# A change to a kernel

A Trainium2 kernel in raw Bass. Each change is traced through the code before it is run; then its result is given, and at the end why.

## The inputs

From the reference program:

~~~python
kernel_name = 'mk_adaln_d2_jaxref_r8_8c9f8e'
~~~

The reference program's inputs, by name, type and shape:

~~~text
L0_attn_x: float32 [8, 512, 128]
L0_attn_Wc_down: float32 [128, 64]
L0_attn_Wq_up: float32 [64, 128]
L0_attn_Wkv_up: float32 [64, 16]
L0_attn_Wc_proj: float32 [128, 128]
L0_ffn_Wr: float32 [128, 8]
L0_ffn_W1: float32 [8, 128, 512]
L0_ffn_b1: float32 [8, 512]
L0_ffn_W2: float32 [8, 512, 128]
L0_ffn_b2: float32 [8, 128]
L0_c: float32 [8, 128]
L0_wmod: float32 [128, 768]
L1_attn_W_qkv: float32 [128, 384]
L1_attn_ln_gamma: float32 [8]
L1_attn_ln_beta: float32 [8]
L1_attn_W_proj: float32 [128, 128]
L1_attn_b_proj: float32 [128]
L1_ffn_W_r: float32 [128, 128]
L1_ffn_W_k: float32 [128, 128]
L1_ffn_W_v: float32 [128, 128]
L1_ffn_mu_r: float32 [128]
L1_ffn_mu_k: float32 [128]
L1_c: float32 [8, 128]
L1_wmod: float32 [128, 768]
~~~

## The kernel

This version passes the check below. Parts that the changes do not touch are left out, as marked.

~~~python
from contextlib import ExitStack
import concourse.bass as bass
from concourse import mybir
F32 = mybir.dt.float32
BF16 = mybir.dt.bfloat16
I32 = mybir.dt.int32
ALU = mybir.AluOpType
ACT = mybir.ActivationFunctionType
AX_X = mybir.AxisListType.X
P = 128
NB, T, D = 8, 512, 128
NT = T // P
NTILE = NB * NT
NH, DH = 16, 8
LAT = 64
NE, DI = 8, 512
# ... lines 17 to 22 left out
PARTS = 3
NPR = PARTS * PARTS * DH
KM = NPR + PARTS
QW = 32
KF = P - QW + 1
QB = 3
NSTEP = 10
STEPS = [(g, i) for g in range(NT) for i in range(g + 1)]
W1WIN = 64
DIGITS = 15
UNROLL = 5
NCH = 6
NQB = T // QW
NHG = NH * QW // P
def max_groups():
    out = []
    for j in range(NQB):
        per = min(512 // (QW * (j + 1)), NHG)
        out += [(j, list(range(c, min(c + per, NHG)))) for c in range(0, NHG, per)]
    return out
GROUPS = max_groups()
NGRP = len(GROUPS)
HEAD_STEPS, BODY_STEPS = 2, 7
SLOTS = 4
# ... lines 47 to 53 stand in the diff
    n = (HEAD_STEPS + BODY_STEPS) * SLOTS - MX_REST
    acc = 0
    for k, c in enumerate(cost):
        s, x = divmod(min(int(acc / sum(cost) * n), n - 1), SLOTS)
        if s < HEAD_STEPS:
            out[NSTEP - HEAD_STEPS + s, x].append((2, k))
        else:
            out[s - HEAD_STEPS, x].append((1, k))
        acc += c
    return out
PLACES = spread_groups()
CHUNKS = [[k for x in range(SLOTS) for k in PLACES[s, x]] for s in range(NSTEP)]
class Shared:
    pass
class Misc:
    def __init__(self, order, banks):
        self.banks = banks
        self.index = {u: k for k, u in enumerate(order)}
    def __contains__(self, u):
        return u in self.index
    def bank(self, u):
# ... lines 75 to 118 left out
def program(nc, ctx, ins, out):
    def sb(name, shape, dt=F32):
        return ctx.enter_context(nc.sbuf_tensor(name, shape, dt))
    def sem(name):
        return ctx.enter_context(nc.semaphore(name))
# ... lines 124 to 127 left out
    def sb0(name, shape, dt=F32):
        return a0.enter_context(nc.sbuf_tensor(name, shape, dt))
    def dram(name, shape, dt):
        return nc.dram_tensor(name, shape, dt, kind="Internal").ap()
    d_q = [dram(f"d_q{i}", [PARTS, DH, NH, T], BF16) for i in range(2)]
    d_k = [dram(f"d_k{i}", [PARTS, DH, T], BF16) for i in range(2)]
    d_m = [dram(f"d_m{i}", [PARTS, NH, T], BF16) for i in range(2)]
    d_y = [dram(f"d_y{i}", [NH, DH + 1, T], F32) for i in range(2)]
    d_r = [dram(f"d_r{i}", [NH, T], F32) for i in range(2)]
# ... lines 137 to 149 left out
    modT = sb("modT", [P, 2, NCH, NB])
    modR = sb("modR", [NB, 2, NCH * D])
    zrow = sb("zrow", [P, D])
    biti = sb("biti", [P, DIGITS + 1, 3], I32)
    bitf = sb("bitf", [P, DIGITS])
    WT = sb("WT", [P, 3, D])
    GG = sb("GG", [P, NB, D])
    WPG = sb("WPG", [P, NB, D])
    WVG = sb("WVG", [P, NB, D])
    BPG = sb("BPG", [P, NB, D])
    m1 = sb("m1", [P, 2])
    gmean = sb("gmean", [P, 2 * NH])
    w_qkv = sb("w_qkv", [P, 3 * D])
    w_proj = sb("w_proj", [P, D])
    b_proj = sb("b_proj", [P, D])
    w_cm = sb("w_cm", [P, 3, D])
    mu = sb("mu", [P, 2])
    gamma = sb("gamma", [P, 1])
    beta = sb("beta", [P, 1])
    SC = sbm("SC", [P, NE, NTILE])
    w1 = sbm("w1", [P, NE, DI])
# ... lines 171 to 177 stand in the diff
    siluT = sb0("siluT", [P, 2, NB])
    wmod = sb0("wmod", [P, 2, NCH * D])
    gtmp = sb0("gtmp", [NB, 2, 2, D])
    w_down = sb0("w_down", [P, LAT])
    w_q = sb0("w_q", [LAT, D])
    w_kv = sb0("w_kv", [LAT, 2 * DH])
    w_cp = sb0("w_cp", [P, D])
    w_r = sb0("w_r", [P, NE])
    Q = [sb0(f"Q{i}", [P, NH, T], BF16) for i in range(QB)]
    K = [sb0(f"K{i}", [P, T], BF16) for i in range(QB)]
    VE = [sb0(f"VE{i}", [P, NT, 32]) for i in range(QB)]
    PR = [sb0(f"PR{i}", [P, 4, 512]) for i in range(2)]
    MX = [sb0(f"MX{i}", [P, 64]) for i in range(2)]
    stat = sb0("stat", [P, NT, 6])
    mv = [sb0(f"mv{i}", [P, NT, 2]) for i in range(2)]
    ve = sb0("ve", [P, NT])
    rs = [sb0(f"rs{i}", [P, NT]) for i in range(2)]
    xn = sb0("xn", [P, NT, D])
    hT = sb0("hT", [P, T])
    downT = sb0("downT", [LAT, P])
    w_fold = sb0("w_fold", [P, D + 2 * DH])
    qs = sb0("qs", [P, PARTS, T], BF16)
    qr = sb0("qr", [P, T])
    ks = sb0("ks", [P, PARTS, P], BF16)
    kr = sb0("kr", [P, P])
    ms = sb0("ms", [64, PARTS, P], BF16)
    mr = sb0("mr", [64, P])
    ysb = [sb0(f"ysb{i}", [P, 512]) for i in range(2)]
    yt = sb0("yt", [P, T])
    lc = sb0("lc", [P, NH * T // P])
    rc = sb0("rc", [P, NH * T // P])
    rl = sb0("rl", [P, T])
    yn = sb0("yn", [P, T])
    wg = sb0("wg", [P, D])
    cb = [sb0(f"cb{i}", [P, 3, D]) for i in range(2)]
    stat2 = sb0("stat2", [P, NT, 6])
    mv2 = sb0("mv2", [P, NT, 2])
    ve2 = sb0("ve2", [P, NT])
    rs2 = sb0("rs2", [P, NT])
    xn2 = sb0("xn2", [P, NT, D])
    tab = sb0("tab", [P, NT, ROW])
    h2T = sb0("h2T", [P, T])
    lgm = sb0("lgm", [P, NT])
    lge = sb0("lge", [P, NT, NE])
    lgx = sb0("lgx", [P, NT, NE])
    lgs = sb0("lgs", [P, NT])
    lgr = sb0("lgr", [P, NT])
    s_x = [sem("x_loaded0"), sem("x_loaded1"), sem("x_loaded_rest")]
# ... lines 226 to 231 stand in the diff
    s_downT, s_downT_cp, s_fold, s_fold_cp = (sem("w_down_transposed"), sem("w_down_copied"), sem("w_folded"),
                                              sem("w_fold_copied"))
    s_mod_e, s_silu, s_modps, s_modR = sem("mod_exp"), sem("silu_ready"), sem("mod_ps_full"), sem("mod_rows_done")
    names = ["sT_full", "exp_done", "pv_done", "mx_full", "red_done", "misc_full", "misc_free",
             "mv_rdy", "xn_rdy", "q1_rdy", "q2_rdy", "q3_rdy", "k1_rdy", "k2_rdy", "k3_rdy",
             "m_rdy", "y_ev", "rc_rdy", "yn_rdy", "wg_rdy", "mv2_rdy", "xn2_rdy", "h2_rdy", "lgx_rdy", "tab_rdy"]
    S = {n: sem("a0_" + n) for n in names}
    dnames = ["q_st0", "q_st1", "k_st0", "k_st1", "q_in0", "q_in1", "m_st", "m_in0", "m_in1", "y_st0", "y_st1",
              "yt_in", "lc_in", "r_st", "rl_in", "h_st", "tab_st", "cb_st", "cb_in0", "cb_in1"]
    DS = {n: sem("a0_" + n) for n in dnames}
    s_dve, s_pool = sem("dve_chain"), sem("pool_chain")
    tl_pe, tl_dve, tl_rs = sem("a0_last_pe"), sem("a0_last_dve"), sem("a0_last_rstd")
    tab7 = BPG[:, :, :].rearrange("p b d -> p (b d)")[:, 0:NT * ROW].rearrange("p (i f) -> p i f", f=ROW)
    SCh = WPG[:, 0:2, :].rearrange("p h (e x) -> p h e x", x=P // NE)
    hT7 = GG[:, 0:NT, :].rearrange("p i d -> p (i d)")
    upper, upm, group = WVG[:, 0, :], WVG[:, 1, :], WVG[:, 2, :]
    yrows = xn
    first_weights = [(cT[:, 0, :], ins["L0_c"].rearrange("b d -> d b")), (cT[:, 1, :], ins["L1_c"].rearrange("b d -> d b")),
                     (wmod[:, 0, :], ins["L0_wmod"])]
    qkv_weights = [(w_down[:, :], ins["L0_attn_Wc_down"]), (w_q[:, :], ins["L0_attn_Wq_up"]),
                   (w_kv[:, :], ins["L0_attn_Wkv_up"])]
    other_weights = [(wmod[:, 1, :], ins["L1_wmod"]), (w_cp[:, :], ins["L0_attn_Wc_proj"]), (w_r[:, :], ins["L0_ffn_Wr"])]
    def per_head(name):
        return bass.AP(ins[name].tensor, 0, [[0, NH], [1, DH], [1, 1]])
    late_weights = [
        (w_qkv[:, :], ins["L1_attn_W_qkv"]), (w_proj[:, :], ins["L1_attn_W_proj"]),
        (b_proj[:, :], bass.AP(ins["L1_attn_b_proj"].tensor, 0, [[0, P], [1, D]])),
# ... lines 259 to 275 left out
    def bc(ap, shape):
        return ap.to_broadcast(shape)
    def tensor_part(pe):
# ... lines 279 to 307 left out
        def scores_T(b, s, half):
# ... lines 309 to 316 left out
            q_, k_ = Q[b % QB], K[b % QB]
            for c in range(2):
                j = 2 * half + c
                for kt in range(NT):
                    o = QW * kt
                    out_ = ps_s[half][o:o + QW, 512 * c:512 * c + 512]
                    if i == g and kt > j:
                        last = nc.tensor.matmul(out_, maskT[:, QW:2 * QW], bc(identb[:, 0:1], [P, 512]),
                                                start=True, stop=True, tile_position=(0, o))
                    else:
                        r = P if i == g and kt == j else KF
                        last = nc.tensor.matmul(out_, k_[0:r, P * i + o:P * i + o + QW],
                                                q_[0:r, :, P * g + QW * j:P * g + QW * j + QW],
                                                start=True, stop=True, tile_position=(0, o))
            last.then_inc(S["sT_full"], 1)
        def values(t, part):
# ... lines 333 to 341 left out
            for j in range(4):
                last = nc.tensor.matmul(ps_y[32 * j:32 * j + 32, :], VE[b % QB][:, i, :], PR[t % 2][:, j, :],
                                        start=(i == 0), stop=(i == g), tile_position=(0, 32 * j))
            last.then_inc(S["pv_done"], 1)
        def maxima(n, groups):
            for o, k in groups:
                b = n + o
                if not 0 <= b < NB:
                    continue
                j, cs = GROUPS[k]
                G = NGRP * b + k
                w = QW * (j + 1)
                if k == 0:
                    pe.wait_ge(DS[f"q_in{b % 2}"], QIN * (b // 2 + 1))
                    if b < QB:
                        pe.wait_ge(s_kc[b], 32)
                if G == 0:
                    pe.wait_ge(s_mq, 1)
                acquire(("max", G))
                mx = ring[R0.place["max", G]]
                for x, c in enumerate(cs):
# ... lines 363 to 370 stand in the diff
                    o = QW * hh
                    last = nc.tensor.matmul(diag[o:o + QW], identb[:, o:o + QW],
                                            bc(maskQ[:, :].unsqueeze(1), [P, len(cs), QW]), start=False, stop=True,
                                            tile_position=(0, o), skip_group_check=True)
                last.then_inc(S["mx_full"], 1)
        def misc(kind, b):
            acquire((kind, b))
            m = ring[R0.place[kind, b]]
            if kind == "hT":
                pe.wait_ge(S["xn_rdy"], b + 1)
                for i in range(NT):
                    last = nc.tensor.transpose(m[:, P * i:P * i + P], xn[:, i, :], ident[:, :])
            elif kind == "q":
                last = nc.tensor.matmul(m[:, :], w_fold[:, 0:D], hT[:, :], start=True, stop=True)
            elif kind == "k":
                pe.wait_ge(S["misc_free"], M0.full(("hT", b)))
                if b == 0:
                    pe.wait_ge(s_fold_cp, 1)
                for i in range(NT):
                    last = nc.tensor.matmul(m[32 * i:32 * i + DH, 0:P], w_fold[:, D:D + DH], hT[:, P * i:P * i + P],
                                            start=True, stop=True, tile_position=(0, 32 * i))
# ... lines 392 to 479 left out
    def scalar_part(act):
# ... lines 481 to 488 left out
        def misc(kind, b):
# ... lines 490 to 496 left out
            elif kind == "q":
                full((kind, b))
                if b >= 1:
                    act.wait_ge(DS[f"q_st{(b - 1) % 2}"], 16 * PARTS * ((b - 1) // 2 + 1))
# ... lines 501 to 518 left out
                act.wait_ge(tl_pe, Y - 2 - NT * LB + 1)
            elif Y >= 2:
                act.wait_ge(DS[f"y_st{Y % 2}"], 64 * (Y // 2))
            nc.scalar.activation(ysb[Y % 2][:, :], ps_y[:, :], ACT.Copy).then_inc(S["y_ev"], 1)
        for n in range(-LEAD, NB + TAIL):
            for s in range(NSTEP):
                t = NSTEP * n + s
                if 0 <= n < NB:
                    for half in range(2):
                        act.wait_ge(S["sT_full"], 2 * t + half + 1)
                        if t >= 2:
                            act.wait_ge(S["pv_done"], t - 1)
                        by_head = PR[t % 2][:, :, :].rearrange("p a (l q) -> p (a l) q", q=P)
                        by_head = by_head[:, :, 2 * QW * half:2 * QW * half + 2 * QW]
                        nc.scalar.activation(by_head.rearrange("p h (c x) -> p c h x", x=QW),
                                             ps_s[half][:, :].rearrange("p (c h x) -> p c h x", c=2, x=QW), ACT.Exp,
                                             scale=DH ** -0.5).then_inc(S["exp_done"], 1)
                if 0 <= t - 1 < NSTEP * NB:
                    b, ps = divmod(t - 1, NSTEP)
                    g, i = STEPS[ps]
                    if g == i:
# ... lines 540 to 545 stand in the diff
                    nc.scalar.activation(lgx[:, :, :], lge[:, :, :], ACT.Exp).then_inc(S["lgx_rdy"], 1)
        for (lo, hi), done in zip(TILES, (10, 15)):
            act.wait_ge(tl_dve, done)
            nc.scalar.activation(lgx[:, lo:hi, :], lge[:, lo:hi, :], ACT.Exp).then_inc(S["lgx_rdy"], 1)
        barrier(act, 1)
# ... lines 551 to 556 stand in the diff
            nc.vector.memset(v[:, :, :], 0.0)
        lk(nc.vector.memset(VE[0][:, :, :], 0.0))
        for v in VE:
            nc.vector.memset(v[:, :, DH:DH + 1], 1.0)
        dve.wait_ge(s_mod_e, 1)
        lk(nc.vector.tensor_scalar_add(sT_e[:, :, :], sT_e[:, :, :], 1.0))
        lk(nc.vector.reciprocal(siluT[:, :, :], sT_e[:, :, :]))
        nc.vector.tensor_tensor(siluT[:, :, :], siluT[:, :, :], cT[:, :, :], ALU.mult).then_inc(s_silu, 1)
        def modulation_columns():
            dve.wait_ge(s_modps, 1)
            lk(nc.vector.tensor_copy(modT[:, 0, 0:2, :].rearrange("p c b -> p (c b)"), ps_y[:, 0:2 * NB]))
            nc.vector.tensor_scalar_add(modT[:, 0, 1, :], modT[:, 0, 1, :], 1.0).then_inc(s_modT, 1)
        def block_mask():
            dve.wait_ge(s_eye, 1)
            for o in range(0, P, QW):
                last = nc.vector.tensor_copy(maskQ[o:o + QW, :], maskT[o:o + QW, o:o + QW])
            last.then_inc(s_mq, 1)
        def modulation_rows():
            dve.wait_ge(s_modps, 2)
            lk(nc.vector.tensor_copy(modT[:, 1, :, :].rearrange("p c b -> p (c b)"), ps_y[:, 2 * NB:(2 + NCH) * NB]))
# ... lines 577 to 601 left out
        def misc(kind, b):
# ... lines 603 to 614 left out
            elif kind == "v":
                full((kind, b))
                nc.vector.tensor_copy(VE[b % QB][:, :, 0:DH],
                                      m[:, 0:NT * DH].rearrange("p (i d) -> p i d", d=DH)).then_inc(S["misc_free"], 1)
            elif kind == "m":
                full((kind, b))
                if b >= 1:
                    dve.wait_ge(DS["m_st"], 16 * PARTS * b)
# ... lines 623 to 631 left out
            elif kind == "lg":
# ... lines 633 to 637 left out
                nc.vector.tensor_tensor(lge[:, :, :], lg, bc(lgm[:, :].unsqueeze(2), [P, NT, NE]),
# ... lines 639 to 643 left out
        def gates(b, lo, hi, out_):
# ... lines 645 to 649 left out
            lk(nc.vector.tensor_tensor(out_[:, lo:hi, D:ROW], lgx[:, lo:hi, :],
                                       bc(lgr[:, lo:hi].unsqueeze(2), [P, hi - lo, NE]), ALU.mult))
# ... lines 652 to 665 left out
        def last_rows(g, bank_, done):
# ... lines 667 to 670 left out
            nc.vector.tensor_tensor(yrows[:, g, :].rearrange("p (j l d) -> p l j d", j=4, l=4), v4[:, :, :, 0:DH],
                                    bc(r4.unsqueeze(3), [P, 4, 4, DH]), ALU.mult).then_inc(tl_dve, 1)
# ... lines 673 to 692 left out
        def last_logits(k, bank_, done):
# ... lines 694 to 699 left out
            nc.vector.tensor_tensor(lge[:, lo:hi, :], lg, bc(lgm[:, lo:hi].unsqueeze(2), [P, hi - lo, NE]),
                                    ALU.subtract).then_inc(tl_dve, 1)
        def last_gates(k):
            lo, hi = TILES[k]
            gates(LB, lo, hi, tab7).then_inc(tl_dve, 1)
        for n in range(-LEAD, NB + TAIL):
            for s in range(NSTEP):
                for o, k in CHUNKS[s]:
                    b = n + o
                    if 0 <= b < NB:
                        j, cs = GROUPS[k]
                        G = NGRP * b + k
                        w = QW * (j + 1)
                        dve.wait_ge(S["mx_full"], G + 1)
                        if k == 0 and b >= 2:
                            dve.wait_ge(S["misc_full"], M0.full(("m", b - 2)))
                        c = NHG * j + cs[0]
                        nc.vector.tensor_reduce(MX[b % 2][:, c:c + len(cs)],
                                                ring[R0.place["max", G]][:, 0:len(cs) * w].rearrange("p (x w) -> p x w", w=w),
                                                AX_X, ALU.max).then_inc(S["red_done"], 1)
                b = n + 2 if n == -LEAD and s == 0 else n + 3
                if 0 <= b < NB and (s == 8 or b == 0):
# ... lines 722 to 727 stand in the diff
                    dve.wait_ge(S["misc_free"], M0.full(("pj", b)))
                    if b >= 1:
                        dve.wait_ge(S["xn2_rdy"], b)
                    norm_stats(X[:, NT * b:NT * b + NT, :], stat2, mv2, S["mv2_rdy"])
                b = n - 1
                if 0 <= b < LB and s == 1:
                    dve.wait_ge(DS[f"cb_in{b % 2}"], 16 * (b // 2 + 1))
                    nc.vector.tensor_tensor(wg[:, :], cb[b % 2][:, 0, :], w_cp[:, :], ALU.mult).then_inc(S["wg_rdy"], 1)
                if 0 <= b < LB and s == 3:
                    dve.wait_ge(DS["lc_in"], 16 * (b + 1))
                    if b >= 1:
                        dve.wait_ge(DS["r_st"], 16 * b)
                    nc.vector.reciprocal(rc[:, :], lc[:, :]).then_inc(S["rc_rdy"], 1)
                for kind, b in misc_at(n, s):
                    misc(kind, b)
                if n == LB and s in (2, 4, 7):
                    last_rows((2, 4, 7).index(s), ring[0], (2, 4, 7).index(s) + 1)
                if n == LB and s == 5:
                    gates(LB - 2, 0, NT, tab).then_inc(S["tab_rdy"], 1)
                if n == LB and s == 6:
                    b = LB - 1
# ... lines 749 to 757 left out
                    dve.wait_ge(DS["tab_st"], 16 * b)
                    dve.wait_ge(S["misc_full"], M0.full(("h2", b - 1)))
                    shifted(b, 0, NT, tab).then_inc(S["h2_rdy"], 1)
                if n == LB and s == 8:
                    last_copy(hT, ring[1], 0, 4)
                if n == LB and s == 9:
                    dve.wait_ge(S["h2_rdy"], LB)
                    last_add(0, ring[0], 5)
                if n == NB and s == 0:
                    gates(LB - 1, 0, NT, tab).then_inc(S["tab_rdy"], 1)
                    last_h(0)
                    last_rows(3, ring[2], 6)
                    dve.wait_ge(S["misc_full"], M0.full(("lg", LB - 1)))
                    last_copy(hT7, ring[1], 0, 7)
                    last_copy(hT, ring[2], 1, 8)
                    last_logits(0, ring[0], 9)
                    last_add(1, ring[2], 10)
                    last_gates(0)
                    last_h(1)
                    last_copy(hT7, ring[2], 1, 11)
                    last_logits(1, ring[2], 12)
# ... lines 779 to 784 stand in the diff
                    gates(b, 0, NT, tab).then_inc(S["tab_rdy"], 1)
        barrier(dve, 1)
    def gpsimd_part(pool):
        def lk(ins):
            link(pool, s_pool, ins)
        lk(nc.gpsimd.memset(ident[:, :], 0.0))
        lk(nc.gpsimd.affine_select(out=ident[:, :], in_=ident[:, :], compare_op=ALU.not_equal, fill=1.0, base=0,
                                   pattern=[[-1, P]], channel_multiplier=1))
        lk(nc.gpsimd.memset(identb[:, :], 0.0))
        lk(nc.gpsimd.affine_select(out=identb[:, :], in_=identb[:, :], compare_op=ALU.not_equal, fill=1.0, base=0,
                                   pattern=[[-1, P]], channel_multiplier=1))
        lk(nc.gpsimd.memset(maskT[:, :], 0.0))
        lk(nc.gpsimd.affine_select(out=maskT[:, :], in_=maskT[:, :], compare_op=ALU.is_ge, fill=-BIG, base=0,
                                   pattern=[[-1, P]], channel_multiplier=1))
        lk(nc.gpsimd.memset(KC[:, :], 0.0))
        lk(nc.gpsimd.affine_select(out=KC[:, :].rearrange("r (a x) -> r a x", x=QW),
                                   in_=KC[:, :].rearrange("r (a x) -> r a x", x=QW), compare_op=ALU.not_equal, fill=-BIG,
                                   base=NPR + 1 - KF, pattern=[[0, NQB], [-1, QW]], channel_multiplier=1))
        lk(nc.gpsimd.memset(KC[0:PARTS, :], -1.0))
# ... lines 804 to 810 stand in the diff
                last = nc.gpsimd.tensor_scalar(dst[:, i, :], src[:, i, :], m_[:, i, 0:1], r_[:, i:i + 1],
                                               ALU.subtract, ALU.mult)
            last.then_inc(rdy, 1)
        def router_tables():
            nc.gpsimd.memset(biti[:, DIGITS, :], 0)
            for r in range(DIGITS):
                place = 1 << (2 * (DIGITS - 1 - r))
                for k in range(3):
                    nc.gpsimd.memset(biti[:, r, k:k + 1], (k + 1) * place)
                nc.gpsimd.memset(bitf[:, r:r + 1], float(place))
            lk(nc.gpsimd.memset(upper, 1.0))
            lk(nc.gpsimd.affine_select(out=upper, in_=upper, compare_op=ALU.is_ge, fill=0.0, base=-1,
                                       pattern=[[1, P]], channel_multiplier=-1))
            lk(nc.gpsimd.memset(upm, 0.0))
            lk(nc.gpsimd.affine_select(out=upm, in_=upm, compare_op=ALU.is_ge, fill=-1.0, base=-1,
                                       pattern=[[1, P]], channel_multiplier=-1))
            lk(nc.gpsimd.memset(group, 1.0))
            NG = P // NE
            gv = group.rearrange("p (a b) -> p a b", b=NG)
            lk(nc.gpsimd.affine_select(out=gv, in_=gv, compare_op=ALU.is_ge, fill=0.0, base=0,
                                       pattern=[[-NG, NE], [0, NG]], channel_multiplier=1))
            lk(nc.gpsimd.affine_select(out=gv, in_=gv, compare_op=ALU.is_ge, fill=0.0, base=NG - 1,
                                       pattern=[[NG, NE], [0, NG]], channel_multiplier=-1))
        for n in range(-LEAD, NB + TAIL):
            for s in range(NSTEP):
                b = n + 2 if n == -LEAD and s == 0 else n + 3
                if 0 <= b < NB and (s == 8 or b == 0):
                    pool.wait_ge(S["mv_rdy"], b + 1)
                    lk(nc.gpsimd.tensor_scalar(ve[:, :], mv[b % 2][:, :, 1], EPS, None, ALU.add))
                    lk(nc.gpsimd.tensor_tensor(rs[b % 2][:, :], ve[:, :], neghalf[:, :], ALU.pow))
                    if b >= 1:
                        pool.wait_ge(S["misc_full"], M0.full(("hT", b - 1)))
                    norm_apply(xn, X[:, NT * b:NT * b + NT, :], mv[b % 2], rs[b % 2], S["xn_rdy"])
                    if b == 0:
                        lk(nc.gpsimd.memset(onehot[:, :, :], 0.0))
                        lk(nc.gpsimd.affine_select(out=onehot[:, :, :], in_=onehot[:, :, :], compare_op=ALU.not_equal, fill=1.0,
                                                   base=0, pattern=[[-1, NB], [0, P]], channel_multiplier=1))
                b = n + 2
                if 0 <= b < NB and s == 1:
                    pool.wait_ge(S["k2_rdy"], b + 1)
                    nc.gpsimd.tensor_tensor(ks[:, 2, :], kr[:, :], ks[:, 1, :], ALU.subtract).then_inc(S["k3_rdy"], 1)
                if 0 <= b < NB and s == 2:
                    pool.wait_ge(S["q2_rdy"], b + 1)
                    nc.gpsimd.tensor_tensor(qs[:, 2, :], qr[:, :], qs[:, 1, :], ALU.subtract).then_inc(S["q3_rdy"], 1)
                b = n - 2
                if 0 <= b < LB - 1 and s == 0:
                    pool.wait_ge(S["mv2_rdy"], b + 1)
                    lk(nc.gpsimd.tensor_scalar(ve2[:, :], mv2[:, :, 1], EPS, None, ALU.add))
                    lk(nc.gpsimd.tensor_tensor(rs2[:, :], ve2[:, :], neghalf[:, :], ALU.pow))
                    if b >= 1:
                        pool.wait_ge(S["h2_rdy"], b)
                    norm_apply(xn2, X[:, NT * b:NT * b + NT, :], mv2, rs2, S["xn2_rdy"])
                if 0 <= b < LB - 1 and s == 3:
                    pool.wait_ge(S["xn2_rdy"], b + 1)
                    pool.wait_ge(DS[f"cb_in{b % 2}"], 16 * (b // 2 + 1))
                    if b >= 1:
                        pool.wait_ge(DS["tab_st"], 16 * b)
                        pool.wait_ge(S["misc_full"], M0.full(("h2", b - 1)))
                    h = tab[:, :, 0:D]
                    lk(nc.gpsimd.tensor_tensor(h, xn2[:, :, :], bc(cb[b % 2][:, 2:3, :], [P, NT, D]), ALU.mult))
                    nc.gpsimd.tensor_tensor(h, h, bc(cb[b % 2][:, 1:2, :], [P, NT, D]),
                                            ALU.add).then_inc(S["h2_rdy"], 1)
                b = n - 1
                if 0 <= b < LB and s == 6:
                    pool.wait_ge(DS["yt_in"], 16 * (b + 1))
                    pool.wait_ge(DS["rl_in"], 16 * (b + 1))
                    if b >= 1:
                        pool.wait_ge(S["misc_full"], M0.full(("pj", b - 1)))
# ... lines 879 to 890 left out
    def sync_part(sp):
# ... lines 892 to 911 left out
        for n in range(-LEAD, NB + TAIL):
            for s in range(NSTEP):
# ... lines 914 to 919 left out
                b = n - 1
                if 0 <= b < LB and s == 0:
                    for par in range(2):
                        sp.wait_ge(DS[f"y_st{par}"], 64 * 2 * (b + 1))
                    if b >= 1:
                        sp.wait_ge(S["rc_rdy"], b)
                        sp.wait_ge(S["yn_rdy"], b)
                    y = d_y[b % 2]
                    sp.dma_start(lc[:, :], bass.AP(y.tensor, DH * T, [[(DH + 1) * T, NH], [64, T // 64], [1, 64]])
                                 ).then_inc(DS["lc_in"], 16)
                    sp.dma_start(yt[:, :], bass.AP(y.tensor, 0, [[(DH + 1) * T, NH], [T, DH], [1, T]])
                                 ).then_inc(DS["yt_in"], 16)
                if 0 <= b < LB and s == 4:
                    sp.wait_ge(S["rc_rdy"], b + 1)
                    if b >= 2:
                        sp.wait_ge(DS["rl_in"], 16 * (b - 1))
                    r = d_r[b % 2]
                    sp.dma_start(r.rearrange("h (a q) -> (h a) q", q=64), rc[:, :]).then_inc(DS["r_st"], 16)
                    sp.wait_ge(DS["r_st"], 16 * (b + 1))
                    sp.dma_start(rl[:, :], bass.AP(r.tensor, 0, [[T, NH], [0, DH], [1, T]])).then_inc(DS["rl_in"], 16)
                if (n, s) in LIMIT_ROWS:
# ... lines 941 to 947 stand in the diff
                if 0 <= n < NB and s == 5:
                    if n == 0:
                        sp.wait_ge(DS["cb_st"], 16)
                    if n >= 2:
                        sp.wait_ge(S["h2_rdy"], n - 1)
                    sp.dma_start(cb[n % 2][:, :, :].rearrange("p a d -> p (a d)"),
                                 bass.AP(d_cb.tensor, 3 * D * n, [[0, P], [1, 3 * D]])).then_inc(DS[f"cb_in{n % 2}"], 16)
                b = n + 2
                if 0 <= b < NB and s == 2:
                    par = b % 2
                    sp.wait_ge(S["k3_rdy"], b + 1)
                    if b >= 2:
                        sp.wait_ge(DS[f"q_in{par}"], QIN * (b // 2))
                    for i in range(NT):
                        sp.dma_start(bass.AP(d_k[par].tensor, P * i, [[T, DH], [DH * T, PARTS], [1, P]]),
                                     ks[32 * i:32 * i + DH, :, :]).then_inc(DS[f"k_st{par}"], 16)
                if 0 <= b < NB and s == 3:
                    par = b % 2
                    sp.wait_ge(DS[f"k_st{par}"], 64 * (b // 2 + 1))
                    for c in range(PARTS):
                        sp.dma_start(K[b % QB][24 * c:24 * c + 24, :],
                                     bass.AP(d_k[par].tensor, c * DH * T, [[0, PARTS], [T, DH], [1, T]])
                                     ).then_inc(DS[f"q_in{par}"], 16)
                    sp.wait_ge(S["q3_rdy"], b + 1)
# ... lines 972 to 984 stand in the diff
                    sp.wait_ge(S["m_rdy"], b + 1)
                    if b >= 2:
                        sp.wait_ge(DS[f"m_in{par}"], 48 * (b // 2))
                    for a in range(PARTS):
                        sp.dma_start(bass.AP(d_m[par].tensor, a * NH * T, [[QW, NQB], [4 * T, NHG], [T, 4], [1, QW]]),
                                     ms[:, a, :]).then_inc(DS["m_st"], 16)
                    sp.wait_ge(DS["m_st"], 16 * PARTS * (b + 1))
                    for a in range(PARTS):
                        sp.dma_start(Q[b % QB][NPR + a:NPR + a + 1, :, :], d_m[par][a:a + 1, :, :]
                                     ).then_inc(DS[f"m_in{par}"], 16)
                if (s == 7 and 0 <= n - 2 < LB - 2) or (n, s) in ((LB, 4), (NB, 0)):
                    b = n - 2
                    sp.wait_ge(S["misc_free"], M0.full(("h2", b)))
                    sp.dma_start(d_hT[:, T * b:T * b + T], h2T[:, :]).then_inc(DS["h_st"], 16)
                if 0 <= n < NB and s == 9:
                    for dst, src in late_weights[n::NB]:
                        sp.dma_start(dst, src, allow_slow_non_contiguous=True).then_inc(s_lw, 16)
                    if n == 0:
                        sp.dma_start(d_acc.rearrange("(i p) d -> p i d", p=P),
                                     bc(zrow[:, :].unsqueeze(1), [P, NTILE, D])).then_inc(s_lw, 16)
                b = n - 2
# ... lines 1006 to 1037 left out
    g.computed = sem("experts_computed")
# ... lines 1039 to 1071 left out
def moe(nc, ctx, g):
# ... lines 1073 to 1075 left out
    def sem(name):
        return ctx.enter_context(nc.semaphore(name))
    def bc(ap, shape):
        return ap.to_broadcast(shape)
    NG = P // NE
# ... lines 1081 to 1142 left out
    consts, r_ps, r_sel = sem("r_consts"), sem("r_products"), sem("r_selections")
    rnd, cnt_rdy, sum_rdy = sem("r_round_chain"), sem("r_counts"), sem("r_sums")
    b2_in = sem("m_b2_loaded")
    SCORES_T, THRESHOLDS, ABOVE, EQUAL, IOTAS, RANKS = range(1, 7)
    THR_ROWS, IS_ABOVE, IS_EQUAL, NEEDED, SELECTED = range(1, 6)
    R_rdy, l_ps, l_free, idx_rdy = sem("m_onehot"), sem("m_list_ps"), sem("m_list_copied"), sem("m_idx")
    gat = [[sem(f"m_gathered{i}_{h}") for h in range(2)] for i in range(4)]
    scat = sem("m_scattered")
    x_ps, x_cp, h_ps, h_cp, o_ps, o_cp, oT_ps, y_rdy = (sem("m_" + n) for n in
# ... lines 1152 to 1154 left out
    d_in = [sem(f"m_rows_loaded{c}") for c in range(4)]
    gb_ps, gb_cp, b2g_rdy = sem("m_gate_column_ps"), sem("m_gate_column"), sem("m_b2_gated")
    wT_ps, wT_cp, gg_ps, gg_cp = sem("p_wT_ps"), sem("p_wT"), sem("p_gates_ps"), sem("p_gates")
# ... lines 1158 to 1161 left out
    def gpsimd_part(pool):
# ... lines 1163 to 1166 left out
        nc.gpsimd.tensor_tensor(b2g[:, :], gbT[:, :], bc(b2T[:, 0:1], [P, NB]), ALU.mult).then_inc(b2g_rdy, 1)
        pool.wait_ge(g.tab_st, 16 * NB)
        def gathers(rx):
# ... lines 1170 to 1173 left out
            for k in range(NS):
                nc.gpsimd.indirect_dma_start(out=XG[rx % 4][:, k, :], out_offset=None, in_=g.d_tab,
                                             in_offset=bass.IndirectOffsetOnAxis(ap=idx[:, rx + 1, k:k + 1], axis=0)
                                             ).then_inc(gat[rx % 4][k // 4], 16)
        def scatters(rx):
            if rx >= 1:
                pool.wait_ge(scat, 16 * NS * rx)
            for k in range(NS):
                if k % 4 == 0:
                    pool.wait_ge(y_rdy, 2 * rx + k // 4 + 1)
                nc.gpsimd.indirect_dma_start(out=g.d_acc, out_offset=bass.IndirectOffsetOnAxis(ap=idx[:, rx + 1, k:k + 1], axis=0),
# ... lines 1185 to 1196 left out
    def vector_part(dve):
# ... lines 1198 to 1209 left out
        with dve.Fori(0, DIGITS // UNROLL) as q:
            for x in range(UNROLL):
# ... lines 1212 to 1217 left out
                V.tensor_tensor(nxt[:, :], bc(thr[:, 0:1], [P, 3]),
                                biti[:, bass.ds(r + 1, 1), :].rearrange("p o k -> p (o k)"), ALU.bitwise_or)
# ... lines 1220 to 1223 left out
                V.tensor_tensor(take[:, :], takef[:, :], bitf[:, bass.ds(r, 1)], ALU.mult).then_inc(rnd, 1)
                dve.wait_ge(rnd, 4 * r + 3)
                V.tensor_tensor(cand[:, :], nxt[:, :], bc(take[:, 0:1], [P, 3]), ALU.bitwise_or).then_inc(rnd, 1)
# ... lines 1227 to 1229 left out
        V.tensor_copy(thb[:, :], bc(thr[:, :].bitcast(F32), [P, P])).then_inc(r_sel, 1)
# ... lines 1231 to 1233 left out
        V.tensor_tensor(gt[:, :, :], g.SC[:, :, :], bc(TH[:, :].unsqueeze(2), full3), ALU.is_gt).then_inc(r_sel, 1)
        V.tensor_tensor(eq[:, :, :], g.SC[:, :, :], bc(TH[:, :].unsqueeze(2), full3), ALU.is_equal).then_inc(r_sel, 1)
# ... lines 1236 to 1245 left out
        lk(V.tensor_tensor(sel[:, :, :], pos[:, :, :], bc(need[:, :].unsqueeze(2), full3), ALU.is_lt))
# ... lines 1247 to 1257 left out
        def tile_onehot(e):
            wide = [P, NTILE, NS]
            lk(V.tensor_tensor(ohA[:, :, :], bc(stile[:, e, :].unsqueeze(2), wide), bc(kval[:, :].unsqueeze(1), wide),
                               ALU.is_equal))
            V.tensor_tensor(A[:, e, :, 0:NS], ohA[:, :, :], bc(iota[:, 0:NTILE].unsqueeze(2), wide), ALU.mult)
            lk(V.tensor_scalar(A[:, e, :, NS:2 * NS], ohA[:, :, :], iota_p[:, 0:1], None, ALU.mult))
        def onehot(rx):
# ... lines 1265 to 1267 left out
            V.tensor_tensor(R[rx % 2][:, :, :], bc(ps_r[:, 0:P].unsqueeze(1), [P, NTILE, P]),
                            bc(slotf[:, rx + 1, :].unsqueeze(2), [P, NTILE, P]), ALU.is_equal).then_inc(R_rdy, 1)
# ... lines 1270 to 1282 left out
        V.scalar_tensor_tensor(qk4, bc(g.gmean[:, :].unsqueeze(2), [P, 2 * NH, DH]), -1.0 / DH, qk4, ALU.mult, ALU.add)
# ... lines 1284 to 1292 left out
        for it in range(LOOP, len(ITS)):
            e, j = ITS[it], it - LOOP
            rx = e - 1
            if e:
# ... lines 1297 to 1299 left out
                for h in range(2):
# ... lines 1301 to 1304 left out
                    V.tensor_tensor(Y[rx % 2][:, 4 * h:4 * h + 4, :], ps_o[h][:, :].rearrange("p (k d) -> p k d", d=D),
                                    bc(XG[rx % 4][:, 4 * h:4 * h + 4, D + e:D + e + 1], [P, 4, D]),
# ... lines 1307 to 1435 left out
        for it in range(LOOP, len(ITS)):
# ... lines 1437 to 1491 left out
        for it in range(len(ITS)):
# ... lines 1493 to 1521 left out
HU = NH // 2
# ... lines 1523 to 1570 left out
def block1(nc, ctx, g, out):
# ... lines 1572 to 1574 left out
    def sem(name):
        return ctx.enter_context(nc.semaphore(name))
    def bc(ap, shape):
        return ap.to_broadcast(shape)
# ... lines 1579 to 1587 left out
    head = sb("head", [P, NH])
# ... lines 1589 to 1599 left out
    var = [sb(f"var{i}", [P, NT, 2 * NH]) for i in range(2)]
    nwt = sb("nwt", [P, NT, 2 * NH])
    half = sb("half", [P, NT, 2 * NH], I32)
    rq = [sb(f"rq{i}", [P, NT, 2 * NH]) for i in range(2)]
# ... lines 1604 to 1608 left out
    rcp = sb("rcp", [P, 2, NH])
# ... lines 1610 to 1628 left out
    S = {n: sem("b1_" + n) for n in names}
    k_in = [sem(f"b1_keys_in{i}") for i in range(2)]
    first_keys, head_rdy = sem("b1_first_keys"), sem("b1_head_mask")
    acc_in, o_st = [sem(f"b1_acc_in{i}") for i in range(2)], sem("b1_out_stored")
# ... lines 1633 to 1638 left out
    def keys_loaded(b):
        return 16 * NH * (b // 2 + b % 2)
# ... lines 1641 to 1672 left out
    def first_rows(dve):
# ... lines 1674 to 1677 left out
        lk(V.tensor_tensor(AC[0][:, :, :], AC[0][:, :, :], bc(GG[:, 0:1, :], [P, NT, D]), ALU.mult))
# ... lines 1679 to 1692 left out
    def tensor_part(pe):
        T_ = nc.tensor
        def misc(kind, b):
# ... lines 1696 to 1705 left out
            elif kind[:2] == "qk":
# ... lines 1707 to 1709 left out
                for w in range(2):
                    for h2 in range(2):
                        last = T_.matmul(m[64 * h2:64 * h2 + 64, 2 * D + 64 * w:2 * D + 64 * w + 64],
                                         hT[:, P * i + 64 * w:P * i + 64 * w + 64],
                                         g.w_qkv[:, 2 * D:3 * D].rearrange("c (a b d) -> c b a d", b=2, d=DH)[:, h2],
                                         start=True, stop=True, tile_position=(0, 64 * h2), skip_group_check=True)
# ... lines 1716 to 1720 left out
            elif kind[0] == "n":
                tile = NT * b + int(kind[1])
                pe.wait_ge(S["yrow"], tile + 1)
                for hh in range(2):
                    last = T_.transpose(m[:, P * hh:P * hh + P], yrow[tile % 2][:, P * hh:P * hh + P], ident[:, :])
# ... lines 1726 to 1762 left out
        def scores(U):
# ... lines 1764 to 1773 left out
            for j in range(4):
                q = P * i + 32 * j
                o = P * i + 64 * (j // 2)
                for hh in range(2):
                    last = T_.matmul(ps_s[(U + hh) % SB][32 * j:32 * j + 32, :], QT[b % 2][64 * hh:64 * hh + 64, q:q + 32],
                                     KB[b % 2][64 * hh:64 * hh + 64, :, o:o + 64], start=True, stop=True,
                                     tile_position=(64 * hh, 32 * j))
# ... lines 1781 to 1789 left out
        def values(U):
            b, u = divmod(U, NU)
            i, hh = divmod(u, 2)
            tile = U // 2
            pe.wait_ge(S["pt"], U + 1)
            if hh == 0 and tile >= 1:
                pe.wait_ge(S["yrow"], tile)
            for w in range(2):
                for k in range(HU // 2):
                    c = ((i * HU + k + HU // 2 * hh) * 2 + w) * 2 * DV
                    last = T_.matmul(ps_v[32 * k:32 * k + 32, P * hh + 64 * w:P * hh + 64 * w + 64], VF[b % 3][:, c:c + 32],
                                     PT[U % 2][:, P * k + 64 * w:P * k + 64 * w + 64], start=True, stop=True,
                                     tile_position=(0, 32 * k), skip_group_check=True)
# ... lines 1803 to 1812 left out
    def scalar_part(act):
        A_ = nc.scalar
        A_.activation(KB[1][:, :, :].rearrange("p h (a d) -> p (h a) d", d=D), bc(g.zrow[:, :].unsqueeze(1), [P, HU * T // D, D]),
# ... lines 1816 to 1910 left out
    def vector_part(dve):
# ... lines 1912 to 1931 left out
        def normalise_rows(tile):
# ... lines 1933 to 1939 left out
            V.tensor_tensor(YN[:, i, :].rearrange("p (a b d) -> p a b d", b=2, d=DH), v4[:, :, :, 0:DH],
                            bc(rcp[:, tile % 2, :].rearrange("p (a b) -> p a b", b=2).unsqueeze(3), [P, HU, 2, DH]),
# ... lines 1942 to 1955 left out
        for U in SLOTS1:
            if 0 <= U < NU * NB:
# ... lines 1958 to 1962 left out
                V.tensor_tensor(SU[U % 3][:, :].rearrange("p (h s) -> p h s", h=HU), s3,
                                bc(mxs[U % 2][:, :].unsqueeze(2), [P, HU, 512 // HU]),
# ... lines 1965 to 2042 left out
            for b in at1("qkn", U):
# ... lines 2044 to 2048 left out
                V.tensor_tensor(QKN[:, :, :].rearrange("p i (h d) -> p (i h) d", d=DH),
                                QK[b % 2][:, :, :].rearrange("p i (h d) -> p (i h) d", d=DH),
                                bc(rq[b % 2][:, :, :].rearrange("p i h -> p (i h)").unsqueeze(2),
                                   [P, NT * 2 * NH, DH]), ALU.mult).then_inc(S["qkn"], 1)
    def gpsimd_part(pool):
# ... lines 2054 to 2064 left out
        def add_acc(b):
            a = AC[b % 2]
            pool.wait_ge(acc_in[b % 2], 16 * (b // 2 + 1))
            lk(G.tensor_tensor(a[:, :, :], a[:, :, :], bc(GG[:, b:b + 1, :], [P, NT, D]), ALU.mult))
# ... lines 2069 to 2071 left out
        lk(G.affine_select(out=head[:, :], in_=head[:, :], compare_op=ALU.is_ge, fill=0.0, base=0,
                           pattern=[[-DH, NH]], channel_multiplier=1))
        lk(G.affine_select(out=head[:, :], in_=head[:, :], compare_op=ALU.is_ge, fill=0.0, base=DH - 1,
                           pattern=[[DH, NH]], channel_multiplier=-1))
        G.tensor_tensor(pair[:, :], head[:, 0:HU], head[:, HU:NH], ALU.add).then_inc(head_rdy, 1)
# ... lines 2077 to 2079 left out
        for U in SLOTS1:
# ... lines 2081 to 2086 left out
            for b in at1("bias", U):
                pool.wait_ge(S["xn"], b + 1)
                G.tensor_tensor(rows(b), rows(b), bc(BPG[:, b:b + 1, :], [P, NT, D]), ALU.add).then_inc(S["bp"], 1)
# ... lines 2090 to 2118 left out
    def sync_part(sp):
        ov = out.rearrange("b (i p) d -> b p i d", p=P)
        for U in SLOTS1:
# ... lines 2122 to 2125 left out
            for b in at1("kT", U):
                if b >= 1:
# ... lines 2128 to 2132 left out
                    for h in range(NH):
# ... lines 2134 to 2160 left out
~~~

## The check

Each version is built for the chip and then run in the instruction-level simulator with its race detector on. The run must end, and the outputs must be finite and agree with the reference within bounds. A version can fail by a data race, a semaphore race, a deadlock, NaN or inf, wrong values, a read of memory that it has not written, or a refusal by the build. The simulator fills memory that was never written with NaN and refuses most reads of bytes that still belong to an earlier tile. The race detector takes semaphore waits and drains, with what follows from them, as order. Queue order serves between TensorE's matmuls and transposes, except in the row-tile case below; on another engine it does not order a compute instruction's write after an earlier compute instruction's read, whatever the distance. It also counts as data races, when nothing orders them, two engines on one PSUM bank and 32-partition quadrant, reads included; two matmuls from different row tiles of one tiling mode into one bank and quadrant; and two Pool instructions in which different Q7 cores both read or both write the same 16 partitions, the cores being counted from each operand's start partition. A wait on an engine's compute instruction covers its earlier compute instructions. Most reads of SBUF or PSUM bytes last written under another tensor's name are refused, padding included.

## Change 1, to the kernel above

~~~diff
--- before.py
+++ after.py
@@ -47,7 +47,7 @@
 MX_REST = 2
 NRING = 3
 LIMIT_ROWS = [(-2, 1), (-2, 7), (-1, 2)]
-QIN = 16 * (2 * PARTS + 1)
+QIN = 16 * 2 * PARTS
 def spread_groups():
     cost = [QW * (j + 1) * len(cs) + 500 for j, cs in GROUPS]
     out = {(s, x): [] for s in range(NSTEP) for x in range(SLOTS)}
@@ -171,7 +171,7 @@
     w2 = sbm("w2", [P, NE, NC_DI, D])
     b1T = sbm("b1T", [P, NE, NC_DI])
     KC = sb0("KC", [P - NPR, T], BF16)
-    QC = sb0("QC", [P - KM, T], BF16)
+    QC = sb0("QC", [QW, T], BF16)
     maskQ = sb0("maskQ", [P, QW], BF16)
     cT = sb0("cT", [P, 2, NB])
     sT_e = sb0("sT_e", [P, 2, NB])
@@ -226,6 +226,7 @@
     s_w, s_wqkv, s_wrest = sem("weights_loaded"), sem("qkv_weights_loaded"), sem("other_weights_loaded")
     s_eye, s_modT = sem("masks_ready"), sem("mod_columns_done")
     s_mq = sem("block_mask_ready")
+    s_qz = sem("zero_rows_cleared")
     s_kc = [sem(f"limit_rows_loaded{i}") for i in range(QB)]
     s_lw = sem("late_weights_loaded")
     s_phase = sem("phase_done")
@@ -363,8 +364,8 @@
                     for hh in range(4):
                         o = QW * hh
                         nc.tensor.matmul(mx[o:o + QW, x * w:(x + 1) * w],
-                                         Q[b % QB][0:KF, 4 * c + hh, QW * j:QW * j + QW],
-                                         K[b % QB][0:KF, 0:w], start=(x == 0), stop=False, tile_position=(0, o),
+                                         Q[b % QB][0:NPR, 4 * c + hh, QW * j:QW * j + QW],
+                                         K[b % QB][0:NPR, 0:w], start=(x == 0), stop=False, tile_position=(0, o),
                                          skip_group_check=True)
                 diag = mx[:, 0:len(cs) * w].rearrange("p (x w) -> p x w", w=w)[:, :, w - QW:w]
                 for hh in range(4):
@@ -540,6 +541,16 @@
                         y_out(NT * b + g)
                 for kind, b in misc_at(n, s):
                     misc(kind, b)
+                b = n + 2
+                if 0 <= b < NB and s == 4:
+                    par = b % 2
+                    act.wait_ge(DS[f"q_st{par}"], 48 * (b // 2 + 1))
+                    if b < QB:
+                        act.wait_ge(s_qz, b + 1)
+                    for c in range(PARTS):
+                        act.dma_start(Q[b % QB][24 * c:24 * c + 24].rearrange("r h q -> r (h q)"),
+                                      bass.AP(d_q[par].tensor, 0, [[NH * T, PARTS * DH], [1, NH * T]])
+                                      ).then_inc(DS[f"q_in{par}"], 16)
                 if (s == 8 and 0 <= n - 2 < LB - 2) or (n, s) in ((LB, 5), (NB, 0)):
                     b = n - 2
                     act.wait_ge(S["misc_free"], M0.full(("lg", b)))
@@ -551,6 +562,8 @@
     def vector_part(dve):
         def lk(ins):
             link(dve, s_dve, ins)
+        def clear(q):
+            nc.vector.memset(q[P - 2 * QW:P - QW, :, :].rearrange("r h q -> r (h q)").bitcast(F32), 0.0).then_inc(s_qz, 1)
         nc.vector.memset(neghalf[:, :], -0.5)
         nc.vector.memset(zrow[:, :], 0.0)
         for v in VE[1:]:
@@ -722,6 +735,7 @@
                     dve.wait_ge(s_x[min(b, 2)], 16 if b < 2 else 16 * (NB - 2))
                     norm_stats(X[:, NT * b:NT * b + NT, :], stat, mv[b % 2], S["mv_rdy"])
                     if b == 0:
+                        clear(Q[0])
                         modulation_columns()
                 b = n - 2
                 if 0 <= b < LB - 1 and s == 0:
@@ -779,6 +793,8 @@
                     last_gates(1)
                 if n == -2 and s == 5:
                     block_mask()
+                    for q in Q[1:]:
+                        clear(q)
                     modulation_rows()
                 b = n - 2
                 if 0 <= b < LB - 2 and s == 9:
@@ -804,7 +820,7 @@
         lk(nc.gpsimd.memset(QC[:, :], 1.0))
         lk(nc.gpsimd.affine_select(out=QC[:, :].rearrange("r (a x) -> r a x", x=QW),
                                    in_=QC[:, :].rearrange("r (a x) -> r a x", x=QW), compare_op=ALU.is_ge, fill=0.0,
-                                   base=KM - KF, pattern=[[0, NQB], [-1, QW]], channel_multiplier=1))
+                                   base=-1, pattern=[[0, NQB], [-1, QW]], channel_multiplier=1))
         nc.gpsimd.drain().then_inc(s_eye, 1)
         def norm_apply(dst, src, m_, r_, rdy):
             for i in range(NT):
@@ -941,7 +957,7 @@
                     i = LIMIT_ROWS.index((n, s))
                     sp.wait_ge(s_eye, 1)
                     sp.dma_start(K[i][NPR:P, :], KC[:, :]).then_inc(s_kc[i], 16)
-                    sp.dma_start(Q[i][KM:P, :, :], bc(QC[:, :].unsqueeze(1), [P - KM, NH, T])).then_inc(s_kc[i], 16)
+                    sp.dma_start(Q[i][P - QW:P, :, :], bc(QC[:, :].unsqueeze(1), [QW, NH, T])).then_inc(s_kc[i], 16)
                 if n == -1 and s == 3:
                     sp.wait_ge(s_modR, 2)
                     sp.dma_start(d_cb, modR[:, 0, 2 * D:5 * D]).then_inc(DS["cb_st"], 16)
@@ -972,13 +988,6 @@
                     for a in range(PARTS):
                         sp.dma_start(bass.AP(d_q[par].tensor, a * D * T, [[T, NH], [NH * T, DH], [1, T]]),
                                      qs[:, a, :]).then_inc(DS[f"q_st{par}"], 16)
-                    sp.wait_ge(DS[f"q_st{par}"], 48 * (b // 2 + 1))
-                    sp.dma_start(Q[b % QB][NPR:KM, :, :], bc(QC[0:PARTS, :].unsqueeze(1), [PARTS, NH, T])
-                                 ).then_inc(DS[f"q_in{par}"], 16)
-                    for c in range(PARTS):
-                        sp.dma_start(Q[b % QB][24 * c:24 * c + 24].rearrange("r h q -> r (h q)"),
-                                     bass.AP(d_q[par].tensor, 0, [[NH * T, PARTS * DH], [1, NH * T]])
-                                     ).then_inc(DS[f"q_in{par}"], 16)
                 b = n + 1
                 if 0 <= b < NB and s == 6:
                     par = b % 2
~~~

### Trace

1. The hunks, in order.
- `QIN` goes from 112 to 96.
- `QC` shrinks from 53 rows to 32.
- A new semaphore `s_qz` appears.
- `maxima` contracts over rows 0:72 instead of 0:97 of `Q` and `K`.
- ScalarE gets a block at s == 4 that waits on `q_st` and `s_qz`, and issues three `Q` loads with increments on `q_in`.
- VectorE gets `clear(q)`, a zero memset of rows 64:96, for `Q[0]` at b == 0.
- VectorE clears `Q[1]` and `Q[2]` at (n, s) = (-2, 5).
- The `affine_select` base of `QC` goes from -22 to -1.
- The limit-row DMA now fills `Q[i][96:128]`.
- SP loses its `q_st` wait, the refill of rows 72:75 and the three `Q` loads.

2. Row layout. NPR = 72, KM = 75, KF = 97. Old `QC` row r sat at Q row 75 + r and kept 1 where r - 22 - x >= 0, so Q row 97 + y held 1 for x <= y, and row 96 was zero. New `QC` row r sits at 96 + r and keeps 1 where r - 1 - x >= 0. Row 96 is again zero and row 97 + y is 1 for x <= y, so the two are identical. `KC` puts -BIG where r - 24 - x == 0, at K row 96 + x. The mask term is then -BIG for key > query, as before. The new source `[QW, NH, T]` has 32 rows, matching `Q[i][P - QW:P]`.

3. Are rows 75 to 95 still written? The limit DMA used to cover them; now `clear` writes rows 64 to 95, which meet 96 exactly. Rows 64:72 are overwritten by the c = 2 load (48:72), and 72:75 by the `m_in` DMAs. `K` rows 72:128 still come whole from `KC`. All 128 rows have a writer under the name Q.

4. Legality of the memset. It starts at partition 64 and has 32 partitions. The row of 16 x 512 bf16 is 16384 bytes, contiguous, so 4096 fp32 zeros start on a word. The Trainium skill (VectorE: DVE Perf Modes) allows a zero memset to be issued at 4 bytes per element where the pattern is whole words and 4-byte aligned. SBUF is written, not PSUM, so no narrow-write rule applies.

5. Does `maxima` compute the same numbers on 72 rows? In the old form Q rows 72:75 were refilled with zeros for every b, rows 75:96 met zero rows of `KC`, and row 96 of Q was zero. The rows from 72 to 96 contributed 0. The new 0:72 gives the same products, and the separate `identb`/`maskQ` matmuls still mask the diagonal. Stale maxima in rows 72:75 at b >= 3 are not read by `maxima`. Row 0 start and `tile_position=(0, o)` are kept, so the row tile is still the one at 0. `start=(x == 0)` is untouched.

6. Count on `q_in`. Per b: three K loads on SP plus three Q loads on ScalarE, 6 x 16 = 96 = QIN. For b = 0, PE waits for 96 on `q_in0`; for b = 2, 192; for b = 7, 384 on `q_in1`. No smaller total meets a wait.

7. Can increments of b + 2 fill the count of b, with two issuing engines now? SP at s == 2 for b = 2 waits `DS[f"q_in{par}"], QIN * (b // 2)` = 96 before its `k_st` stores, and the K loads follow at s == 3. ScalarE's loads for b = 2 follow `q_st0` >= 96, reached only by stores SP issues after that same wait. Both sources start after all 96 of b = 0. PE's own wait for b stands before the products of b + 2 on its queue, and `k3_rdy`/`q3_rdy` lead back to those. Closed.

8. `q_st`. ScalarE waits 48 * (b // 2 + 1): 48 for b = 0, 96 for b = 2, 192 for b = 7. Three stores add 48, so only the full count passes, as the DMA page of the Trainium skill requires for landed data. The next stores on that parity come after SP's `q_in` wait, which needs ScalarE's loads complete, so after ScalarE's wait. The same line orders the overwrite of `d_q[par]` after its read.

9. Did anything else rely on the removed SP wait on `q_st`? `qs` is reused for b + 1; ScalarE's `misc("q")` waits `q_st{(b - 1) % 2}` at 48 * ((b - 1) // 2 + 1) first, and the later splits follow it through `q1_rdy` and `q2_rdy`. The SP DMAs of the next block, at s == 6, have their own waits: `m_rdy`, `m_st`.

10. Overwrite of `Q[b % 3]` against the scores of b - 3. For b = 3 the loads are at n = 1, s = 4; scores of b = 0 belong to n = 0. ScalarE's wait on `q_st` implies SP passed `q3_rdy` >= 4, hence the product "q" of b = 3 on PE, issued in iteration 1 if the misc step lies there. The placement of misc kinds is in lines left out; the chain is the one the SP loads had, and ScalarE additionally has its `sT_full` waits up to step 4 of iteration 1, each a completion of PE work past all n = 0 scores. The wait for `sT_full` 2t + 1 with t = 10 alone covers them. Closed. For b = 7, n = 5, the same waits apply.

11. `clear` against its neighbours. `Q[0]`: the memset increments `s_qz` to 1 at n = -2, s = 0; ScalarE waits for 1 at n = -2, s = 4. `Q[1]` and `Q[2]`: increments 2 and 3 at (-2, 5); ScalarE waits for 2 at n = -1 and 3 at n = 0. All increments are from one in-order engine. Limit DMAs touch rows 96:128 only, disjoint. The `m_in` DMA writes rows 72:75 after `m_rdy`, which follows maxima, which waited on `q_in`, which includes loads issued after `s_qz`. PE's scores inherit the same order, and `s_kc[b]` at 32 still counts two DMAs.

12. Deadlock? ScalarE at (-2, 4) needs SP past (-2, 3), Pool's q3 at (-2, 2), `q2_rdy`, and `clear(Q[0])`, which precedes `modulation_columns` and its `s_modps` wait. None of the printed ones asks for ScalarE past step 4. `s_qz` >= 2 needs VectorE past `block_mask` (`s_eye`, from Pool's prologue), in iteration -2, while ScalarE asks at -1. In a middle trip, n = 1, SP at s == 0 waits on `y_st` for b = 0, whose last `y_out` is due at t = 10, s = 0 on ScalarE, before step 4. If misc "q" stood later than step 4 there would be a cycle; `misc_at` is left out. Pool waits `q2_rdy` already at s == 2 and does batch n - 2 work at s == 3, which points to q at step 2 or earlier.

13. Resources. `QC` keeps 1024 bytes per partition; one semaphore is added, and the total cannot be formed. Loads from ScalarE's queue are plain HWDGE copies without cast, legal there.

14. Weighing. No fault was found in values, counts or coverage. The riskiest new access is the ScalarE-issued load of rows 48:72 over a cleared row 64, closed by `act.wait_ge(s_qz, b + 1)`; the next is the `q_in` sum from two queues, closed by SP's `QIN * (b // 2)` wait. The residual risk is a stall through unseen step placement. The forecast is that the version passes.

Verdict before the run: it passes the check (chance of passing: 88 in 100).

### Result

The version passed the check.

## Why change 1 passed

A near version failed with a data race:

~~~text
RaceCondition: Serialization hazard (Pool instruction with Q7 core 0 writing SBUF partitions 64-79 then Pool instruction with Q7 core 4 writing SBUF partitions 64-79): the earlier instruction is Pool instruction #25 and engine Pool is only synchronized with Pool instructions through #24 when the current instruction issues; two Q7 cores both reading, or both writing, the same 16 SBUF partitions at the same time can corrupt data and hang the Pool engine (seen on trn2 hardware). Make the Pool engine wait for the earlier instruction's completion before it issues the current one.
Earlier instruction:
[cut]
~~~

From that version to this one:

~~~diff
--- before.py
+++ after.py
@@ -563,4 +563,6 @@
         def lk(ins):
             link(dve, s_dve, ins)
+        def clear(q):
+            nc.vector.memset(q[P - 2 * QW:P - QW, :, :].rearrange("r h q -> r (h q)").bitcast(F32), 0.0).then_inc(s_qz, 1)
         nc.vector.memset(neghalf[:, :], -0.5)
         nc.vector.memset(zrow[:, :], 0.0)
@@ -734,4 +736,5 @@
                     norm_stats(X[:, NT * b:NT * b + NT, :], stat, mv[b % 2], S["mv_rdy"])
                     if b == 0:
+                        clear(Q[0])
                         modulation_columns()
                 b = n - 2
@@ -791,4 +794,6 @@
                 if n == -2 and s == 5:
                     block_mask()
+                    for q in Q[1:]:
+                        clear(q)
                     modulation_rows()
                 b = n - 2
@@ -818,6 +823,4 @@
                                    base=-1, pattern=[[0, NQB], [-1, QW]], channel_multiplier=1))
         nc.gpsimd.drain().then_inc(s_eye, 1)
-        def clear(q):
-            return nc.gpsimd.memset(q[P - 2 * QW:P - QW, :, :].rearrange("r h q -> r (h q)").bitcast(F32), 0.0)
         def norm_apply(dst, src, m_, r_, rdy):
             for i in range(NT):
@@ -859,5 +862,4 @@
                         lk(nc.gpsimd.affine_select(out=onehot[:, :, :], in_=onehot[:, :, :], compare_op=ALU.not_equal, fill=1.0,
                                                    base=0, pattern=[[-1, NB], [0, P]], channel_multiplier=1))
-                        clear(Q[0]).then_inc(s_qz, 1)
                 b = n + 2
                 if 0 <= b < NB and s == 1:
@@ -867,7 +869,4 @@
                     pool.wait_ge(S["q2_rdy"], b + 1)
                     nc.gpsimd.tensor_tensor(qs[:, 2, :], qr[:, :], qs[:, 1, :], ALU.subtract).then_inc(S["q3_rdy"], 1)
-                    if b == 0:
-                        for q in Q[1:]:
-                            clear(q).then_inc(s_qz, 1)
                 b = n - 2
                 if 0 <= b < LB - 1 and s == 0:
~~~

The row clearing could break most easily. `clear` starts at partition 64 and covers 32 partitions. In the near version it ran on Pool as `clear(Q[0]).then_inc(s_qz, 1)`, outside `lk`. Cores are counted from the start partition, so core 0 writes 64-79, as the message says of instruction #25. A later Pool instruction starting at partition 0 writes 64-79 with core 4. The message says Pool was synchronized only through #24. Likely #25 is this clear, #24 the `lk`-linked `affine_select` on `onehot` before it, and the later one the `ks[:, 2, :]` subtraction. Its wait is on `k2_rdy`, and no printed Pool line waits on `s_qz`.

This version issues `nc.vector.memset(...)` instead, so the clear has no Q7 cores and the hazard cannot arise. The rule comes from the check and the message, which reports it on trn2 hardware. The clear still precedes the load that overwrites rows 64:72, through `act.wait_ge(s_qz, b + 1)`.

The other risk is the split of the `q_in` increments over two issuers. Three K and three Q loads give 6 x 16 = 96 = `QIN`, and SP's `sp.wait_ge(DS[f"q_in{par}"], QIN * (b // 2))` keeps batch b + 2 from filling the count of batch b.

The trace in hindsight. Steps 3, 7 and 11 decided it: row coverage, the `q_in` count over two queues, and `s_qz` ordering each clear before its load. The trace has a gap, however: it never asks why the partition-64 memset stands on VectorE, which is what the near run tests. Step 12 rested on the left-out `misc_at`, and guessed that "q" falls at step 2 or earlier. The pass settles that the placement causes no deadlock in the simulator, not which step it is. Step 11 takes n = -2 for the first clear while the value of `LEAD` is not printed. The trace named no fault, and none appeared.

To carry over. When an added clear starts at a partition other than 0, check which engine issues it: on Pool, cores count from that start, so it needs a completion wait or an explicit drain before a later Pool instruction whose different core writes the same 16 partitions.
